# A change to a kernel

A Trainium2 kernel in raw Bass. Each change is traced through the code before it is run; then its result is given, and at the end why.

## The inputs

From the reference program:

~~~python
kernel_name = 'mk_gnn_resnorm_d4_gnn_r16_3f6014'
~~~

The reference program's inputs, by name, type and shape:

~~~text
x: float32 [1875, 256]
src: int32 [60000]
dst: int32 [60000]
edge_type_2: int32 [60000]
edge_type_8: int32 [60000]
L0_gnn_conv_weights: float32 [8, 4, 256, 64]
L0_gnn_attn_l: float32 [8, 4, 64]
L0_gnn_attn_r: float32 [8, 4, 64]
L0_gnn_h_bias: float32 [256]
L1_gnn_W_rel: float32 [2, 256, 256]
L1_gnn_b_rel: float32 [2, 256]
L1_gnn_W_ih: float32 [1024, 256]
L1_gnn_b_ih: float32 [1024]
L1_gnn_b_hh: float32 [1024]
L1_gnn_W1: float32 [128, 256]
L1_gnn_b1: float32 [128]
L1_gnn_W2: float32 [128, 128]
L1_gnn_b2: float32 [128]
L1_gnn_W3: float32 [256, 128]
L1_gnn_b3: float32 [256]
L2_gnn_W_proj1: float32 [256, 256]
L2_gnn_b_proj1: float32 [256]
L2_gnn_W_l1: float32 [256, 256]
L2_gnn_b_l1: float32 [256]
L2_gnn_W_r1: float32 [256, 256]
L2_gnn_W_proj2: float32 [256, 256]
L2_gnn_b_proj2: float32 [256]
L2_gnn_W_l2: float32 [256, 256]
L2_gnn_b_l2: float32 [256]
L2_gnn_W_r2: float32 [256, 256]
L3_gnn_weight: float32 [256, 256]
L3_gnn_attn_l: float32 [4, 64]
L3_gnn_attn_r: float32 [4, 64]
~~~

## The kernel

This version passes the check below. Parts that the changes do not touch are left out, as marked.

~~~python
import concourse.bass as bass
from concourse import mybir
from contextlib import ExitStack
F32 = mybir.dt.float32
F16 = mybir.dt.float16
BF16 = mybir.dt.bfloat16
I32 = mybir.dt.int32
SP, DVE, PE = mybir.EngineType.SP, mybir.EngineType.DVE, mybir.EngineType.PE
U16 = mybir.dt.uint16
ALU = mybir.AluOpType
ACT = mybir.ActivationFunctionType
AX = mybir.AxisListType
N = 1875
E = 60000
D = 256
P = 128
NT = -(-N // P)
NP = NT * P
NLAST = N - (NT - 1) * P
H = 4
HD = D // H
R8 = 8
R2 = 2
GR = 4
EP = GR * P * P
TILES = -(-E // P)
WIN = 16
WINS = -(-N // WIN)
NW = WINS * WIN
STEPS = E // P + WINS
SH = NT
KW = WIN * SH
PAD_DST = 2047
BIG = 1e30
EPS = 1e-5
Q = 4 * P
FW = D + H
PG = 4
NG = P // PG
OPG = PG // 2 + 1
AU = 32
AS = 8
A_N = (STEPS - AS) // AU
TABS_AT = 10
NFS = 8
SC = -(-STEPS // P)
SFULL = SC - 1
GTAIL = -(-(STEPS - SFULL * P) // PG)
KOW = PG * SC * P
assert SFULL * P <= 512 and PG * P <= 512 and PG * SC * 3 * H <= 512
GB = 7
NGB = TILES // GB
assert NGB * GB == TILES and NGB % 2 == 1
BATCH = 16 * GB
NSLOT = 3
GC_ER, GC_ET, GC_LOOP = 10, 2, 62
LINE = 4
RSTEPS = E // P + NT
RB = 4
RK, PACK = 4, 4096
OPACK = 2 ** 15
assert STEPS % 2 == 0 and AU % 2 == 0 and KW * WINS < OPACK
RBLK = -(-TILES // RB)
RRING = 32
NRB = RRING // RB
RG = 8
RGRP = -(-RSTEPS // RG)
RB8 = 8
ORING = 3
assert NT <= RRING - RB and RRING % RB == 0 and RG == 2 * RB
GROUPS = [(t, min(t + 4, NT)) for t in range(0, NT, 4)]
CW = NW // 4
CN = 3 * P
NC = NP // CN
STRIDE = -(-STEPS // LINE) * LINE
A_SLO, A_KEY, A_DJ, A_IDX, A_WS, A_WI, A_IOT = (STRIDE * i for i in range(7))
A_SEL = 7 * STRIDE
A_F = A_SEL + GR * STEPS
A_SUM = A_F + 4 * Q
A_DG = A_SUM + H * STEPS
A_BIG = A_DG + Q
A_W0 = A_BIG
A_XT0 = A_W0 + 2 * R8 * D
A_FS = A_XT0 + 2 * NP
A_IE = A_DG
A_RING = A_BIG
A_KO = A_RING + 2 * GB * FW
A_OHT = A_KO + 2048
A_ERW = A_OHT + 2048
A_ERS = A_ERW + WINS * 3 * H // 2
A_OH = A_OHT
A_SK = A_OH + AS * (P // 2 + KW)
A_EV = A_ERS
A_ET = A_KO
A_SELT = A_ET + 2 * 4 * P
A_S = A_RING + 4096
A_BA = A_S + H * Q
A_FA = A_ERS
A_CIN, A_CRF, A_CRB = A_SLO, A_WS, A_WS + Q
A_FL = A_DJ
A_NF, A_NL, A_NB = A_SEL + GB * FW, A_F, A_ERS + P * SC * H
assert A_S >= A_RING + 2 * GB * FW
G_EARLY = GR - 1
B_EARLY = -(-G_EARLY * P // GB)
A_OR = 2 * NP
A_TB = A_F + Q
A_DJR = A_F + 3 * Q
A_AL = A_SUM
A_HB = A_AL + H * Q
assert A_SK + 2 * AU <= A_ERS and GB * FW <= GR * STEPS
assert A_TB % LINE == 0 and A_OR + ORING * RG * P <= A_TB and RSTEPS <= Q
A_X = 0
A_XT = A_X + 2 * NP
A_B1 = A_XT + 2 * NP
A_B2 = A_B1 + NT * (D + 2 * H)
A_CH = A_B2 + 2 * NP
A_WT = A_CH + 2 * NW
A_REM = A_WT + 12 * D
A_BI = A_REM + D
A_END = A_BI + 4 * D
MW = 3 * D // 2
A_CNT = A_B1 + NT * MW
A_FB = A_WT - RRING * FW
assert A_FB >= A_HB + D and A_OR >= A_X + NT * D
assert A_CNT + NW <= A_CH and A_B1 + R2 * NT * MW <= A_WT and A_B1 + 12 * CN <= A_CNT
SPAN = (2048 + 1 - (P - 1)) // P - 1
assert A_FS + NFS * 2 * FW <= A_END and A_BA + H * Q <= A_FA and A_FA + H * Q <= A_NB and A_NB + Q <= A_END and A_NF + Q <= A_NL and A_CRB + Q <= A_X + (NT - 1) * D and A_CIN + 2 * Q <= A_FL and A_FL + 2 * Q <= A_WS and A_ERS + P * SC * H <= A_END and A_KO + 3 * KOW // 2 <= A_ERW
def build(nc, rec, x, xT, edge0, w0, a0l, a0r, cols, hrow, wrel, brow, wih, w1, w2, w3, b3, wp1, bp1, wl1, bl1, wr1, wp2, bp2, wl2, bl2, wr2,
          wt3, a3l, a3r, out):
    ctx = ExitStack()
    with ctx:
        sb = lambda n, s, d: ctx.enter_context(nc.sbuf_tensor(n, s, d))
        sem = lambda n: ctx.enter_context(nc.semaphore(n))
        feat_t = nc.dram_tensor("feat_table", (NP * R8, FW), F32).ap()
        rows_t = nc.dram_tensor("edge_rows", (P, TILES * FW), F32).ap()
        er_t = nc.dram_tensor("er_table", (NP * R8, H), F32).ap()
        xt_t = nc.dram_tensor("xt_table", (NP, D + 2 * H), F32).ap()
        sorted_t = nc.dram_tensor("sorted_records", (EP, 4), I32).ap()
        al_t = nc.dram_tensor("al_table", (NP, H), F32).ap()
        AR = sb("arena", [P, A_END], F32)
        ADJ = sb("adjacency", [P, R2, NW * SH], U16)
# ... lines 142 to 151 left out
        GI = sb("gather_idx", [P, 2, GB], I32)
        TCOL = sb("step_tile", [P, SC], F32)
        BC = sb("bias_cols", [P, 32], F32)
        ST = sb("ln_stats", [P, NT, 6], F32)
        MV = sb("ln_mean_var", [P, NT, 2], F32)
        RS = sb("ln_rstd", [P, NT], F32)
        RC = sb("recip_count", [P, NT], F32)
# ... lines 159 to 161 left out
        SCOL = sb("step_times_128", [P, SC], F32)
        NXT = sb("next_tile", [P, GR, 4], I32)
        FLG = sb("unsorted_flag", [P, 1], I32)
        FLF = sb("unsorted_count", [P, 3], F32)
        RD = sb("lane_ends", [P, 2, GR * H], F32)
        BANKS = ctx.enter_context(nc.psum_tensor("bank", [P, 8 * 512], F32))
        PS = [BANKS[:, 512 * i:512 * (i + 1)] for i in range(8)]
        def ar(off, *dims, dt=None):
            n = 1
            for d in dims:
                n *= d
            v = AR[:, off:off + n]
            if len(dims) == 2:
                v = v.rearrange("p (a b) -> p a b", b=dims[1])
            elif len(dims) == 3:
                v = v.rearrange("p (a b c) -> p a b c", b=dims[1], c=dims[2])
            return v
        EARLY = ADJ[:, :, :].rearrange("p r k -> p (r k)").bitcast(F32)
        RL = EARLY[:, 0:4 * Q].bitcast(I32)
        RLv = RL.rearrange("p (n f) -> p n f", f=4)
        LI = EARLY[:, 4 * Q:5 * Q].bitcast(I32)
        LJ = EARLY[:, 5 * Q:6 * Q].bitcast(I32)
        IDm = EARLY[:, 7 * Q:8 * Q]
        AT = EARLY[:, 8 * Q:8 * Q + 4 * Q * 2].rearrange("p (a n) -> p a n", a=2)
        TMP = EARLY[:, 16 * Q:20 * Q]
        VL = EARLY[:, 20 * Q:20 * Q + 128].rearrange("p (k n) -> p k n", k=2)
        ELS = EARLY[:, 21 * Q:21 * Q + NT * 64].rearrange("p (t n) -> p t n", n=64)
        SB0 = 24 * Q
        DT = EARLY[:, SB0:SB0 + Q]
        DLO, DHI = EARLY[:, SB0 + Q:SB0 + 2 * Q], EARLY[:, SB0 + 2 * Q:SB0 + 3 * Q]
        RT = EARLY[:, SB0 + 3 * Q:SB0 + 7 * Q].bitcast(I32)
        LD = EARLY[:, SB0 + 7 * Q:SB0 + 8 * Q]
# ... lines 194 to 196 left out
        CUR = EARLY[:, SB0 + 10 * Q + 16:SB0 + 10 * Q + 32]
        TOT = EARLY[:, SB0 + 10 * Q + 32:SB0 + 10 * Q + 48]
        RNK = EARLY[:, SB0 + 10 * Q + 48:SB0 + 10 * Q + 52]
        POS = EARLY[:, SB0 + 10 * Q + 52:SB0 + 10 * Q + 53].bitcast(I32)
        RS4 = EARLY[:, SB0 + 10 * Q + 56:SB0 + 10 * Q + 60].bitcast(I32)
        NTL = GR * P
        CMR = EARLY[:, SB0:SB0 + Q].bitcast(F16)[:, 0:RSTEPS]
        WSR = EARLY[:, SB0 + Q:SB0 + Q + RSTEPS]
        IDR = EARLY[:, SB0 + 2 * Q:SB0 + 2 * Q + RSTEPS]
        IDI = EARLY[:, SB0 + 3 * Q:SB0 + 3 * Q + RSTEPS].bitcast(I32)
        SELR = EARLY[:, 53 * Q:53 * Q + GR * RSTEPS // 2].bitcast(F16).rearrange("p (g s) -> p g s", g=GR)
        SEL16 = EARLY[:, 50 * Q:50 * Q + GR * STEPS // 2].bitcast(F16).rearrange("p (g s) -> p g s", g=GR)
        FL16 = EARLY[:, SB0 + 4 * Q:SB0 + 4 * Q + 3 * Q // 2].bitcast(F16).rearrange("p (f n) -> p f n", f=3)
        SLO, KEY, DJ, IDX, WS, IOT = (ar(o, STEPS) for o in (A_SLO, A_KEY, A_DJ, A_IDX, A_WS, A_IOT))
        OFF = ar(A_WI, STEPS // 2).bitcast(I32)
        WSI = ar(A_WS, STEPS).bitcast(I32)
        WSI2 = WSI.rearrange("p (n k) -> p n k", k=2)
        SEL = ar(A_SEL, GR, STEPS)
        Fl = ar(A_F, 4, Q)
        DST = Fl[:, 2, :].rearrange("p (g e) -> p g e", g=GR)
        SUM = ar(A_SUM, Q, H)
        AL = ar(A_AL, Q, H)
        DJR = ar(A_DJR, RSTEPS)
        RTAB = ar(A_TB, RSTEPS).bitcast(I32)
        HB = ar(A_HB, D)
        OHR = ar(A_OR, ORING, RG * P)
        DG = EARLY[:, 43 * Q:44 * Q]
        LKEY = EARLY[:, 44 * Q:44 * Q + GR * (P + 1)].rearrange("p (g e) -> p g e", g=GR)
        KEY16 = EARLY[:, 47 * Q:47 * Q + SC * P // 2].bitcast(F16).rearrange("p (c e) -> p c e", e=P)
        OFFP = EARLY[:, 45 * Q + 8:45 * Q + 8 + P * SC].bitcast(I32)
        ERF = EARLY[:, 48 * Q:48 * Q + WINS * H].rearrange("p (w h) -> p w h", h=H)
        ERG = EARLY[:, 49 * Q:49 * Q + WINS * H].rearrange("p (w h) -> p w h", h=H)
        OHS = [AR[:, A_OH + k * (P // 2 + KW):A_OH + k * (P // 2 + KW) + P // 2].bitcast(F16) for k in range(AS)]
        OHK = [AR[:, A_OH + k * (P // 2 + KW) + P // 2:A_OH + (k + 1) * (P // 2 + KW)].bitcast(F16) for k in range(AS)]
        EV = [AR[:, A_EV + k * KW:A_EV + (k + 1) * KW].bitcast(U16).rearrange("p (r k) -> p r k", r=R2) for k in range(AS)]
        W0 = ar(A_W0, 2, R8 * D)
        XT0 = ar(A_XT0, 2, NP)
        FS = ar(A_FS, NFS, 2 * FW).rearrange("p k (r d) -> p k r d", d=FW)
        IE = ar(A_IE, Q).bitcast(I32)
        SLOT = [ar(o, GB, FW) for o in (A_RING, A_RING + GB * FW, A_SEL)]
        KO = [AR[:, A_KO + k * KOW // 2:A_KO + (k + 1) * KOW // 2].bitcast(F16) for k in range(3)]
        ERW = AR[:, A_ERW:A_ERS].bitcast(BF16)
        ERWv = ERW.rearrange("p (w q h) -> p w q h", q=3, h=H)
        ERS, ERSf = AR[:, A_ERS:A_ERS + P * SC * H].rearrange("p (a c h) -> p a c h", c=SC, h=H), ar(A_ERS, P * SC * H)
        ET, SELT = ar(A_ET, 2, 4 * P), ar(A_SELT, 2, 4 * P)
        S, FA, BA = ar(A_S, H, Q), ar(A_FA, H, Q), ar(A_BA, H, Q)
        FL = ar(A_FL, 2, Q)
        NF, NL, NB, CRF, CRB = (ar(o, Q)[0:H, :] for o in (A_NF, A_NL, A_NB, A_CRF, A_CRB))
        CIF, CIB = (ar(A_CIN + Q * j, Q)[0:H, :] for j in range(2))
        UNR = EARLY[0:H, 43 * Q:44 * Q]
        FB, FBf = ar(A_FB, RRING, FW), ar(A_FB, RRING * FW)
        SK = ar(A_SK, 2, AU)
        SLO_KEY = ar(A_SLO, 2, STRIDE)
        X, XT = ar(A_X, NT, D), ar(A_XT, 2, NP)
        B1, B2 = ar(A_B1, NT, D), ar(A_B2, NT, D)
        MT = [AR[:, A_B1 + MW * i:A_B1 + MW * (i + 1)] for i in range(R2 * NT)]
        CNTS = ar(A_CNT, NW)
        def parts(i):
            return [MT[i].bitcast(BF16)[:, D * q:D * (q + 1)] for q in range(3)]
        WIDE = [AR[:, A_B1 + D * i:A_B1 + D * (i + 1)] for i in range(R2 * NT)]
        def chunk(at, k, wide):
            if wide:
                return AR[:, at[1] + k * NW:at[1] + (k + 1) * NW]
            return AR[:, at[0] + k * NW // 2:at[0] + (k + 1) * NW // 2].bitcast(F16)
        REM = ar(A_REM, D)
        CH1, CH2 = (A_XT + 2 * NP - NW, A_B1 + R2 * NT * D), (A_CH, A_CH)
        CNTX = ar(A_XT, NW)
# ... lines 264 to 268 left out
        CH = ar(A_CH, 2, NW)
        HC = [ar(A_WT + 1024 + k * 2 * CN, 2, CN) for k in range(2)]
        WREL = ar(A_WT, 2 * R2, D).rearrange("p (k r) n -> p k r n", k=2)
        WIH = ar(A_WT + 1024, 2, 3 * D)
# ... lines 273 to 277 left out
        BROW = ar(A_BI, 4 * D)
        BPF = AR[:, A_BI:A_BI + 2 * D].bitcast(BF16)
        BP = BPF.rearrange("p (b n) -> p b n", n=D)
        BHI, BMID, BLO = (AR[:, A_CH + 2 * D * j:A_CH + 2 * D * (j + 1)].bitcast(BF16) for j in range(3))
        BREM = ar(A_CH + 6 * D, 4 * D)
        GT = ar(A_B1, 6, CN)
        CC, HN, X1, X2 = ar(A_B1 + 6 * CN, 2, CN), ar(A_B1 + 8 * CN, 2, CN), ar(A_B1 + 10 * CN, CN), ar(A_B1 + 11 * CN, CN)
        names = """bias_ready turn_cols kb_mm ld_rec ld_w0 ld_xt ld_at ld_e3 consts fields idx_mm idx_ev vl_done tab_mm tab_ev tab_st feat_mm
            feat_ev diag_done bc_mm sel_free collected cmp_done ws_mm selr_ready djr_mm sel_ready fld_mm fld_ev steps_done a_oh a_mm a_ev a_add
            pool_link lane_mm lane_ev flags_in flags_mm tail_ready tail_mm cin_ready cin_mm exp_ready exp_done
            alpha_ready als_mm als_ev r_oh r_wgt r_mm ld_hb ld_x ld_bc ld_wt1 ht_ready ht_add
            var_ready std_ready ln_done xt_mm xt_eva xt_evd h_mm h_ev m_mm m_ev chunk_ready chunk_used agg_eva
# ... lines 290 to 295 left out
        g_done = [sem(f"scores_gathered{i}") for i in range(NSLOT)]
        row_dma = [sem(f"row_buffer_moved{i}") for i in range(NRB)]
        fs_all = [16 * len(range(k, 4 * NT, NFS)) for k in range(NFS)]
        g3 = [sem(f"rows_gathered{i}") for i in range(len(GROUPS))]
        r_st = [sem(f"rows_stored{i}") for i in range(NSLOT)]
        REL = S3.rearrange("p a b -> p (a b)")[0:1, 0:RBLK - NRB].bitcast(I32)
        def offsets(engine, step, n, most, table=OFF):
            return nc.values_load_multi_w_load_instructions(
                table[0:1, bass.ds(step, n)],
                engines=[engine], min_val=0, max_val=most,
                skip_runtime_bounds_check_because="window and tile numbers of the walk stay in range for any sorted edges")[1]
        def kc_total(n):
            return PG // 2 * n + min(n, GTAIL)
        block = ctx.enter_context(nc.Block())
        @block.sync
        def _(sp):
            sp.dma_start(RL.rearrange("p (g n) -> p g n", g=GR),
# ... lines 313 to 327 left out
            def store_scores():
                sp.wait_ge(s["tab_ev"], 2)
                sp.dma_start(er_t.rearrange("(t p r) h -> p t (r h)", p=P, r=R8), ELS[:, :, 32:64]).then_inc(s["er_st"], 16)
            for i in range(NT * 4):
                if i == 0:
                    store_scores()
                sp.wait_ge(s["feat_ev"], i + 1)
                sp.wait_ge(s["tab_st"], i + 1)
                c, k = i % 4, i % NFS
                sp.dma_start(ftr[i // 4, :, 2 * c:2 * c + 2, :], FS[:, k, :, :]).then_inc(row_dma[k], 16)
            rows_b = rows_t.rearrange("p (t d) -> p t d", d=FW)
            for b in range(NGB):
                k = b % NSLOT
                sp.wait_ge(g_done[k], BATCH * (b // NSLOT + 1))
                sp.dma_start(rows_b[:, GB * b:GB * (b + 1), :], SLOT[k]).then_inc(r_st[k], 16)
            for k in range(NSLOT):
                sp.wait_ge(r_st[k], 16 * ((NGB + NSLOT - 1 - k) // NSLOT))
            sp.dma_start(HB[0:1, :], hrow).then_inc(s["ld_hb"], 16)
            def first_weights():
                for r in range(R2):
                    sp.dma_start(WREL[:, :, r, :], wrel[r, :, :].rearrange("(k p) n -> p k n", k=2)).then_inc(s["ld_wt1"], 16)
                for i, b in enumerate((brow[0:1, :], brow[1:2, :], b3)):
                    sp.dma_start(BROW[0:3, D * i:D * (i + 1)], b.broadcast_to([3, D])).then_inc(s["ld_wt1"], 16)
            def load_x():
                sp.wait_ge(s["a_add"], STEPS + 1)
                sp.wait_ge(s["ht_ready"], 1)
                sp.dma_start(X[:, 0:NT - 1, :], x[0:(NT - 1) * P, :].rearrange("(t p) d -> p t d", p=P)).then_inc(s["ld_x"], 16)
                sp.dma_start(X[0:NLAST, NT - 1, :], x[(NT - 1) * P:N, :]).then_inc(s["ld_x"], 16)
            for b in range(RBLK):
                t0, t1 = RB * b, min(RB * (b + 1), TILES)
                if b == 0:
                    sp.wait_ge(s["collected"], NGB)
                if b == (A_S - A_FB) // (RB * FW):
                    sp.wait_ge(s["als_mm"], H)
                if b >= NRB:
# ... lines 363 to 400 left out
        def _(pool):
            g = nc.gpsimd
            g.memset(ident[:, :], 0.0).then_inc(s["pool_link"], 1)
            g.memset(ones[:, :], 1.0)
            g.memset(ones16[:, :], 1.0)
            pool.wait_ge(s["pool_link"], 1)
            g.affine_select(out=ident[:, :], in_=ident[:, :], compare_op=ALU.not_equal, fill=1.0, base=0,
                            pattern=[[-1, P]], channel_multiplier=1)
            g.memset(ident16[:, :], 0.0).then_inc(s["pool_link"], 1)
            pool.wait_ge(s["pool_link"], 2)
            g.affine_select(out=ident16[:, :], in_=ident16[:, :], compare_op=ALU.not_equal, fill=1.0, base=0,
                            pattern=[[-1, P]], channel_multiplier=1)
            g.iota(iota128[:, :], pattern=[[1, P]], base=0, channel_multiplier=0, allow_small_or_imprecise_dtypes=True)
            g.iota(iota480[:, :], pattern=[[1, R2 * KW]], base=0, channel_multiplier=0, allow_small_or_imprecise_dtypes=True)
            g.iota(iota16[:, :], pattern=[[1, WIN]], base=0, channel_multiplier=0, allow_small_or_imprecise_dtypes=True)
            g.iota(IOT, pattern=[[1, STEPS]], base=0, channel_multiplier=0, allow_small_or_imprecise_dtypes=True)
            g.iota(pcol[:, :], pattern=[[P, GR]], base=0, channel_multiplier=1, allow_small_or_imprecise_dtypes=True)
            g.iota(w16col[:, :], pattern=[[0, 1]], base=0, channel_multiplier=WIN, allow_small_or_imprecise_dtypes=True)\
             .then_inc(s["consts"], 1)
            pool.wait_ge(s["flag_ready"], 1)
            unsorted = pool.value_load(FLG[0:1, 0:1], min_val=0, max_val=EP)
            with pool.If(unsorted >= 1):
                g.memset(TRI, 1.0).then_inc(s["srt_t"], 1)
                g.memset(TRIT, 1.0).then_inc(s["srt_t"], 1)
                pool.wait_ge(s["srt_t"], 2)
                g.affine_select(out=TRI, in_=TRI, compare_op=ALU.is_gt, fill=0.0, base=0,
                                pattern=[[-1, P]], channel_multiplier=1)
                g.affine_select(out=TRIT, in_=TRIT, compare_op=ALU.is_gt, fill=0.0, base=0,
                                pattern=[[1, P]], channel_multiplier=-1).then_inc(s["srt_tv"], 1)
                with pool.Fori(0, NTL) as i:
                    pool.wait_ge(s["srt_e"], i + 1)
                    pool.sem_inc(s["pool_gate"], 1)
                    g.indirect_dma_start(out=sorted_t, out_offset=bass.IndirectOffsetOnAxis(ap=POS, axis=0),
                                         in_=RS4, in_offset=None).then_inc(s["srt_put"], 16)
                pool.wait_ge(s["srt_put"], 16 * NTL)
                pool.dma_start(RL.rearrange("p (g n) -> p g n", g=GR),
                               sorted_t.rearrange("(g t e) f -> t g (e f)", g=GR, t=P)).then_inc(s["ld_sorted"], 16)
            pool.wait_ge(s["er_st"], 16)
            pool.dma_start(ERF, er_t[0:NW * R8, :].rearrange("(w c) h -> c w h", c=P)).then_inc(s["er_ld"], 16)
            g.memset(SUM[:, TILES:Q, :], 0.0).then_inc(s["pool_link"], 1)
            pool.wait_ge(s["idx_ev"], 1)
            for k in range(NFS):
                pool.wait_ge(row_dma[k], fs_all[k])
            pool.wait_ge(s["sel_free"], 1)
            for b in range(NGB):
                k = b % NSLOT
                if b >= NSLOT:
                    pool.wait_ge(r_st[k], 16 * (b // NSLOT))
                    pool.wait_ge(s["collected"], b - NSLOT + 1)
                for j in range(GB):
                    g.indirect_dma_start(out=SLOT[k][:, j, :], out_offset=None, in_=feat_t,
                                         in_offset=bass.IndirectOffsetOnAxis(ap=IE[:, GB * b + j:GB * b + j + 1], axis=0))\
                     .then_inc(g_done[k], 16)
            pool.wait_ge(s["ld_e3"], 16)
            pool.wait_ge(s["t_st"], 32 * len(GROUPS))
            for t in range(NT):
                g.indirect_dma_start(out=AG3[:, t, :], out_offset=None, in_=al_t,
                                     in_offset=bass.IndirectOffsetOnAxis(ap=E3[:, 0, t:t + 1], axis=0)).then_inc(g3[t // 4], 16)
                g.indirect_dma_start(out=G3[:, t, :], out_offset=None, in_=xt_t,
                                     in_offset=bass.IndirectOffsetOnAxis(ap=E3[:, 1, t:t + 1], axis=0)).then_inc(g3[t // 4], 16)
        @block.scalar
        def _(act):
            a = nc.scalar
            def row_scores(i):
                c, k = i % 4, i % NFS
                a.activation(FS[:, k, :, D:FW], ELS[:, i // 4, 8 * c:8 * c + 8].rearrange("p (r h) -> p r h", h=H), ACT.Copy).then_inc(s["tab_st"], 1)
            for i in range(NT * 4):
                if i == NFS:
# ... lines 469 to 472 left out
                if i >= NFS:
                    act.wait_ge(row_dma[i % NFS], 16 * (i // NFS))
                a.activation(FS[:, i % NFS, :, 0:D], PS[i % 4][:, :].rearrange("p (r d) -> p r d", d=D), ACT.Copy).then_inc(s["feat_ev"], 1)
                if i >= NFS:
                    row_scores(i)
            def collect(b):
                act.wait_ge(g_done[b % NSLOT], BATCH * (b // NSLOT + 1))
                a.activation(SUM[:, GB * b:GB * (b + 1), :], SLOT[b % NSLOT][:, :, D:FW], ACT.Copy).then_inc(s["collected"], 1)
            ZN = NW * SH * R2 // 2
            Z0 = 44 * Q
            ZW = Z0 // NG
            def zero(lo, hi):
                return a.activation(EARLY[:, lo:hi], ones[:, 0:1].to_broadcast([P, hi - lo]), ACT.Copy, scale=0.0)
# ... lines 486 to 490 left out
            for g in range(NG):
                if g >= 3:
                    act.wait_ge(s["er_mm"], g - 2)
                for j in range(PG // 2, PG):
                    act.wait_ge(s["kb_mm"], PG * g + j + 1)
                    a.activation(KO[g % 3][:, 512 * j:512 * j + SFULL * P], PS[j][:, 0:SFULL * P], ACT.Copy).then_inc(s["kc_ev"], 1)
                if g < GTAIL:
                    a.activation(KO[g % 3][:, PG * 512:PG * 512 + PG * P], PS[6 + g % 2][:, 0:PG * P], ACT.Copy)\
                     .then_inc(s["kc_ev"], 1)
                zero(ZW * g, ZW * (g + 1))
                if g % 3 == 0 and g:
                    collect(g // 3 - 1)
            act.wait_ge(s["er_mm"], NG)
            for c in range(SC):
                act.wait_ge(s["et_mm"], c + 1)
                if c >= 2:
                    act.wait_ge(s["sc_mm"], c - 1)
                n = min(P, STEPS - P * c)
                a.activation(ET[0:n, c % 2, :], PS[4 + c % 2][0:n, :], ACT.Copy).then_inc(s["et_ev"], 1)
                z = Z0 + (ZN - Z0) // SC * c
                cleared = zero(z, z + (ZN - Z0) // SC if c < SC - 1 else ZN)
                if c % 2:
                    collect(GC_ER + c // 2)
            cleared.then_inc(s["a_add"], 1)
            def a_evac(i, st):
                act.wait_ge(s["a_mm"], i * AU + (st + 1))
                a.activation(EV[st % AS].rearrange("p r k -> p (r k)"), PS[4 + st % 4][:, 0:R2 * KW], ACT.Copy)\
                 .then_inc(s["a_ev"], 1)
            for st in range(AS):
                a_evac(0, st)
            got = GC_ER + GC_ET
            for n in range(A_N):
                for u in range(AU):
                    a_evac(n, AS + u)
                    due = GC_ER + GC_ET + (GC_LOOP - GC_ER - GC_ET) * (AU * n + u + 1) // (A_N * AU)
                    while got < due:
                        collect(got)
                        got += 1
            for st in range(AS + A_N * AU, STEPS):
                a_evac(0, st)
            for b in range(got, B_EARLY):
                collect(b)
            for g in range(GR):
                if g == G_EARLY:
                    for b in range(max(got, B_EARLY), NGB):
                        collect(b)
                act.wait_ge(s["lane_mm"], g + 1)
                a.activation(S[:, :, P * g:P * (g + 1)], PS[g][:, :].rearrange("p (h e) -> p h e", h=H), ACT.Copy)\
                 .then_inc(s["lane_ev"], 1)
# ... lines 540 to 542 left out
            for h in range(H):
                act.wait_ge(s["als_mm"], h + 1)
                a.activation(AL[:, :, h], PS[h][:, :], ACT.Copy).then_inc(s["als_ev"], 1)
            def ln_sqrt(n):
                act.wait_ge(s["var_ready"], n)
                a.activation(RS[:, :], MV[:, :, 1], ACT.Sqrt).then_inc(s["std_ready"], 1)
            def xt_evac(n):
                for q in range(4):
                    act.wait_ge(s["xt_mm"], 8 * n + 2 * q + 1)
                    w = min(512, NP - 512 * q)
                    a.activation(XT[:, 0, 512 * q:512 * q + w], PS[2 * q][:, 0:w], ACT.Copy).then_inc(s["xt_eva"], 1)
            ln_sqrt(1)
            xt_evac(0)
            act.wait_ge(s["ld_bc"], 16)
            def message(n, bank, wide):
                dst = WIDE[n % (R2 * NT)] if wide else parts(n % (R2 * NT))[0]
                a.activation(dst, PS[bank][:, 0:D], ACT.Relu).then_inc(s["hi_ready"], 1)
            def messages1(wide):
# ... lines 561 to 574 left out
                for c in range(R2 * SH):
# ... lines 576 to 578 left out
                    a.activation(chunk(CH1, c % 2, wide), ADJ[:, r, :].rearrange("p (n s) -> p n s", s=SH)[:, :, sh],
                                 ACT.Copy).then_inc(s["chunk_ready"], 1)
            act.wait_ge(s["flag_ready"], 2)
            large = act.value_load(FLG[0:1, 0:1], min_val=0, max_val=P)
# ... lines 583 to 586 left out
            def agg_evac(dst, total):
                act.wait_ge(s["chunk_used"], total)
                for j in range(4):
                    a.activation(dst[:, 1, CW * j:CW * (j + 1)], PS[4 + j][:, 0:CW], ACT.Copy).then_inc(s["agg_eva"], 1)
            agg_evac(XT, R2 * SH)
            funcs = (ACT.Sigmoid, ACT.Sigmoid, ACT.Tanh, ACT.Tanh, ACT.Sigmoid, ACT.Sigmoid)
# ... lines 593 to 606 left out
            for v in range(2):
                def messages2(wide):
                    def cast(c):
                        if c >= 2:
                            act.wait_ge(s["chunk_used"], (R2 + v) * SH + c - 1)
                        a.activation(chunk(CH2, c % 2, wide), ADJ[:, 0, :].rearrange("p (n s) -> p n s", s=SH)[:, :, c],
                                     ACT.Copy).then_inc(s["chunk_ready"], 1)
                    for t in range(NT):
                        act.wait_ge(s["p_mm"], NT * v + t + 1)
# ... lines 616 to 631 left out
            for t in range(NT):
                act.wait_ge(s["t_mm"], t + 1)
                a.activation(XT3[:, t, :], PS[t % 4][:, 0:D + 2 * H], ACT.Copy).then_inc(s["t_ev"], 1)
            for q, (t0, t1) in enumerate(GROUPS):
                act.wait_ge(s["s3_ready"], q + 1)
# ... lines 637 to 640 left out
        def _(dve):
            v = nc.vector
            chain = [0]
            def link(ins):
                chain[0] += 1
                ins.then_inc(s["dve_link"], 1)
                dve.wait_ge(s["dve_link"], chain[0])
            LDv = LD.rearrange("p (g e) -> p g e", g=GR)
            LIf = EARLY[:, 7 * Q:8 * Q].rearrange("p (g e) -> p g e", g=GR)
            def sort_records():
                n = [0]
                def slink(ins):
                    n[0] += 1
                    ins.then_inc(s["srt_link"], 1)
                    dve.wait_ge(s["srt_link"], n[0])
# ... lines 656 to 681 left out
                K = 3
# ... lines 683 to 757 left out
            CMP = TMP[:, 0:STEPS // 2 + 1].bitcast(F16)[:, 0:STEPS]
            v.tensor_scalar(CMP, IOT, cnt[:, 1:2], None, ALU.is_ge).then_inc(s["cmp_done"], 1)
# ... lines 760 to 772 left out
            v.tensor_copy(FL16.rearrange("p f n -> p (f n)"), Fl[:, 0:3, :].rearrange("p f n -> p (f n)")).then_inc(s["sel_ready"], 1)
            dve.wait_ge(s["fld_mm"], 1)
            v.tensor_copy(SLO[:, 0:512], PS[4][:, :])
            v.tensor_copy(SLO[:, 512:STEPS], PS[5][:, 0:STEPS - 512]).then_inc(s["fld_ev"], 1)
# ... lines 777 to 796 left out
            v.scalar_tensor_tensor(RTAB, IDI, float(FW * PACK), WSR, ALU.mult, ALU.add).then_inc(s["steps_done"], 1)
# ... lines 798 to 810 left out
            v.scalar_tensor_tensor(DJR, WSR, -float(P) / D, PS[4][:, 0:RSTEPS], ALU.mult, ALU.add).then_inc(s["sel_free"], 1)
# ... lines 812 to 835 left out
            def rest_of_links(k):
                if k == 0:
                    v.memset(NB[:, Q - 1:Q], 0.0)
                    link(v.tensor_tensor(NB[:, 0:Q - 1], UNR[:, 0:Q - 1], NL[:, 1:Q], ALU.mult))
                else:
                    row = (NB, NL)[k - 1]
                    link(v.tensor_scalar(row, row, -1.0, BIG, ALU.add, ALU.mult))
# ... lines 843 to 851 left out
            def compare(g):
                for j in range(PG // 2):
                    dve.wait_ge(s["kb_mm"], PG * g + j + 1)
                    v.tensor_scalar(KO[g % 3][:, 512 * j:512 * j + SFULL * P], PS[j][:, 0:SFULL * P], pcol[:, 0:1], None, ALU.is_equal)\
                     .then_inc(s["oht"], 1)
                dve.wait_ge(s["kc_ev"], kc_total(g + 1))
                half = KO[g % 3][:, PG // 2 * 512:KOW if g < GTAIL else PG * SFULL * P]
                v.tensor_scalar(half, half, pcol[:, 0:1], None, ALU.is_equal).then_inc(s["oht"], 1)
            def sum_parts(g):
                dve.wait_ge(s["er_mm"], g + 1)
                n = PG * SC
                v.tensor_reduce(ERSf[:, n * H * g:n * H * (g + 1)],
                                PS[4 + g % 2][:, 0:n * 3 * H].rearrange("p (s q h) -> p s h q", q=3, h=H), AX.X, ALU.add)\
                 .then_inc(s["er_red"], 1)
# ... lines 866 to 872 left out
            for c in range(SC):
                n = min(P, STEPS - P * c)
                if c >= 2:
                    dve.wait_ge(s["sc_mm"], c - 1)
                v.tensor_scalar(SELT[0:n, c % 2, :], IOT[0:n, 0:Q], TCOL[0:n, c:c + 1], None, ALU.is_equal).then_inc(s["selt"], 1)
            link(v.tensor_scalar(WSI, WS, float(KW), None, ALU.mult))
            link(v.tensor_single_scalar(OFF, WSI2[:, :, 1], 15, ALU.logical_shift_left))
            link(v.tensor_tensor(OFF, OFF, WSI2[:, :, 0], ALU.bitwise_or))
            def pair_offsets(step, n):
                low = KW * (WINS - 1)
                pairs = offsets(DVE, step, n // 2, low * (OPACK + 1))
                at = []
                for pair in pairs:
                    for half in (pair & (OPACK - 1), pair >> 15):
                        at.append(nc.s_assert_within(half, 0, low, skip_runtime_bounds_check_because="a window's number times its width"))
                return at
            def onehots(st, lo, key):
                v.tensor_scalar(OHS[st % AS], iota128[:, :], lo, None, ALU.is_equal)
                v.tensor_scalar(OHK[st % AS], iota480[:, :], key, None, ALU.is_equal).then_inc(s["a_oh"], 1)
            def add_step(i, st, off):
                dve.wait_ge(s["a_ev"], i * AU + (st + 1))
                dve.wait_ge(s["a_add"], i * AU + (st + 1))
                dst = ADJ[:, :, bass.ds(off, KW)]
                v.tensor_tensor(dst, dst, EV[st % AS], ALU.add).then_inc(s["a_add"], 1)
            dve.wait_ge(s["a_add"], 1)
            def step_cols(st):
                return SLO[:, st:st + 1], KEY[:, st:st + 1]
            for st in range(AS):
                onehots(st, *step_cols(st))
            with dve.Fori(0, A_N) as i:
                offs = pair_offsets(i * (AU // 2), AU)
                dve.wait_ge(s["a_oh"], i * AU + AS)
                v.tensor_copy(SK, SLO_KEY[:, :, bass.ds(i * AU + AS, AU)]).then_inc(s["turn_cols"], 1)
                dve.wait_ge(s["turn_cols"], i + 1)
                for u in range(AU):
# ... lines 908 to 910 left out
            for st in range(A_N * AU, STEPS):
                add_step(0, st, offs[st - A_N * AU])
                if st + AS < STEPS:
                    onehots(AS + st, *step_cols(AS + st))
            dve.wait_ge(s["a_add"], STEPS + 1)
            v.memset(X[:, NT - 1, :], 0.0).then_inc(s["ht_ready"], 1)
            flat = lambda ap: ap.rearrange("p h n -> p (h n)")
# ... lines 918 to 920 left out
            def scan(dst, src, back, ops, heads, lo, hi):
                rev = (lambda ap: ap[:, ::-1]) if back else (lambda ap: ap)
                for h in heads:
                    ins = v.tensor_tensor_scan(rev(dst[:, h, P * lo:P * hi]), rev(FL[:, back, P * lo:P * hi]),
                                               rev(src[:, h, P * lo:P * hi]), -BIG if ops[0] == ALU.add else 0.0, *ops)
                return ins
# ... lines 927 to 966 left out
            def weigh(b):
                t0, t1 = RB * b, min(RB * (b + 1), TILES)
                dve.wait_ge(row_dma[b % NRB], fs_all[b % NRB] + 16 * (b // NRB + 1))
                q = RB * (b % NRB)
                rows = FB[:, q:q + t1 - t0, 0:D].rearrange("p t (h d) -> p t h d", h=H)
                al = AL[:, t0:t1, :].rearrange("p t (h a) -> p t h a", a=1).to_broadcast([P, t1 - t0, H, HD])
                v.tensor_tensor(rows, rows, al, ALU.mult).then_inc(s["r_wgt"], 1)
            def places(i):
                n = min(RG, RSTEPS - RG * i)
                if i >= ORING:
                    dve.wait_ge(s["r_mm"], RG * (i - ORING + 1))
                v.tensor_tensor(OHR[:, i % ORING, 0:n * P].rearrange("p (s j) -> p s j", j=P),
                                iota128[:, :].rearrange("p (a j) -> p a j", a=1).to_broadcast([P, n, P]),
                                DJR[:, RG * i:RG * i + n].rearrange("p (s a) -> p s a", a=1).to_broadcast([P, n, P]),
                                ALU.is_equal).then_inc(s["r_oh"], 1)
            dve.wait_ge(s["alpha_ready"], H)
            for k in range(NSLOT):
                dve.wait_ge(r_st[k], 16 * ((NGB + NSLOT - 1 - k) // NSLOT))
            for i in range(RGRP):
                places(i)
                if i == 0:
# ... lines 988 to 1023 left out
            def xt_evac(n):
                for q in range(4):
                    dve.wait_ge(s["xt_mm"], 8 * n + 2 * q + 2)
                    w = min(512, NP - 512 * q)
                    v.tensor_copy(XT[:, 1, 512 * q:512 * q + w], PS[2 * q + 1][:, 0:w]).then_inc(s["xt_evd"], 1)
            def bias_parts(n):
                row = lambda ap: ap[0:3, 0:n * D]
                part = lambda q: ident[0:3, q:q + 1]
                link(v.tensor_copy(row(BHI), row(BROW)))
                link(v.tensor_tensor(row(BREM), row(BROW), row(BHI), ALU.subtract))
                link(v.tensor_copy(row(BMID), row(BREM)))
                link(v.tensor_tensor(row(BLO), row(BREM), row(BMID), ALU.subtract))
                link(v.tensor_scalar(row(BPF), row(BHI), part(0), None, ALU.mult))
                link(v.scalar_tensor_tensor(row(BPF), row(BMID), part(1), row(BPF), ALU.mult, ALU.add))
                v.scalar_tensor_tensor(row(BPF), row(BLO), part(2), row(BPF), ALU.mult, ALU.add).then_inc(s["bias_ready"], 1)
                dve.wait_ge(s["bias_ready"], n - 2)
# ... lines 1040 to 1043 left out
            def rest(n, slot, bank, done, before):
                hi, mid, lo = parts(slot)
                dve.wait_ge(s["hi_ready"], n + 1)
                if before:
                    dve.wait_ge(done, before)
                link(v.scalar_tensor_tensor(REM, PS[bank][:, 0:D], 0.0, hi, ALU.max, ALU.subtract))
                link(v.tensor_copy(mid, REM))
                v.tensor_tensor(lo, REM, mid, ALU.subtract).then_inc(done, 1)
            def no_rest(n, done):
                dve.wait_ge(s["hi_ready"], n + 1)
                dve.sem_inc(s["dve_link"], 2)
                dve.sem_inc(done, 1)
# ... lines 1056 to 1063 left out
            def agg_evac(dst, total):
                dve.wait_ge(s["chunk_used"], total)
                for j in range(4):
                    v.tensor_copy(dst[:, 0, CW * j:CW * (j + 1)], PS[j][:, 0:CW])
                v.memset(dst[:, :, NW:NP], 0.0).then_inc(s["agg_evd"], 1)
# ... lines 1069 to 1184 left out
        def _(pe):
# ... lines 1186 to 1215 left out
            def score_tables():
                pe.wait_ge(s["vl_done"], 4)
                for t in range(NT):
                    for k in range(2):
                        ins = mm(PS[6 + t // 8][:, 64 * (t % 8):64 * (t % 8 + 1)], XT0[:, k, P * t:P * (t + 1)],
                                 VL[:, k, :], start=(k == 0), stop=(k == 1))
                ins.then_inc(s["tab_mm"], 1)
            def last_destinations():
                pe.wait_ge(s["diag_done"], 1)
                pe.wait_ge(s["idx_ev"], 1)
                mm(PS[4][:, :], ones[:, :], DG, start=True, stop=True).then_inc(s["bc_mm"], 1)
            def windows_begun():
                pe.wait_ge(s["tab_ev"], 2)
                pe.wait_ge(s["cmp_done"], 1)
                CMP = TMP[:, 0:STEPS // 2 + 1].bitcast(F16)[:, 0:STEPS]
                mm(PS[5][:, :], ones16[:, :], CMP[:, 0:512], start=True, stop=True)
                mm(PS[6][:, 0:STEPS - 512], ones16[:, :], CMP[:, 512:STEPS], start=True, stop=True)
                mm(PS[7][:, 0:RSTEPS], ones16[:, :], CMR, start=True, stop=True).then_inc(s["ws_mm"], 1)
            def select(lhs, b0):
                for (bank, lo, hi) in ((b0, 0, 512), (b0 + 1, 512, STEPS)):
                    for g in range(GR):
                        ins = mm(PS[bank][:, 0:hi - lo], lhs(g), SEL16[:, g, lo:hi], start=(g == 0), stop=(g == GR - 1))
                return ins
            def step_field(n, f):
                if n == 0:
                    pe.wait_ge(s["sel_ready"], 1)
                if n >= 2:
                    pe.wait_ge(s["fld_ev"], n - 1)
                select(lambda g: FL16[:, f, P * g:P * (g + 1)], 4 + 2 * (n % 2)).then_inc(s["fld_mm"], 1)
            def step_keys(c):
                pe.wait_ge(s["fld_ev"], 2)
                if c >= 2:
                    pe.wait_ge(s["key_ev"], c - 1)
                n = min(P, STEPS - P * c)
                for g in range(GR):
                    ins = mm(PS[6 + c % 2][0:n, 0:P + 1], SEL[:, g, P * c:P * c + n], LKEY[:, g, :],
                             start=(g == 0), stop=(g == GR - 1))
                ins.then_inc(s["key_mm"], 1)
            def row_places():
                pe.wait_ge(s["selr_ready"], 1)
                pe.wait_ge(s["steps_done"], 1)
                for g in range(GR):
                    ins = mm(PS[4][:, 0:RSTEPS], FL16[:, 2, P * g:P * (g + 1)], SELR[:, g, :], start=(g == 0), stop=(g == GR - 1))
                ins.then_inc(s["djr_mm"], 1)
            between = {TABS_AT: score_tables, 16: last_destinations, 19: windows_begun, 22: lambda: step_field(0, 0),
                       24: lambda: step_field(1, 2), 27: lambda: step_field(2, 1)}
# ... lines 1262 to 1265 left out
            for i in range(4 * NT):
# ... lines 1267 to 1269 left out
                if i >= 4:
                    pe.wait_ge(s["feat_ev"], i - 3)
                for k in range(2):
                    ins = mm(PS[c][:, :], XT0[:, k, P * t:P * (t + 1)], W0[:, k, 512 * c:512 * (c + 1)],
# ... lines 1274 to 1279 left out
            ins.then_inc(s["flags_mm"], 1)
            pe.wait_ge(s["steps_done"], 1)
            pe.wait_ge(s["erw_ready"], 1)
            pe.wait_ge(s["key_ev"], SC)
            pe.wait_ge(s["feat_ev"], NT * 4)
            def broadcast_keys(g):
                for j in range(PG):
# ... lines 1287 to 1298 left out
            def er_group(g):
                offs = offsets(PE, PG * SC * g, PG * SC, 3 * H * (WINS - 1), OFFP)
                pe.wait_ge(s["oht"], OPG * (g + 1))
                if g >= 2:
                    pe.wait_ge(s["er_red"], g - 1)
                for j in range(PG):
                    for c in range(SC if g < GTAIL else SFULL):
                        k = SC * j + c
                        lo = 512 * j + P * c if c < SFULL else 512 * PG + P * j
                        ins = mm(PS[4 + g % 2][:, 3 * H * k:3 * H * (k + 1)], KO[g % 3][:, lo:lo + P],
                                 ERW[:, bass.ds(offs[k], 3 * H)], start=True, stop=True)
                ins.then_inc(s["er_mm"], 1)
# ... lines 1311 to 1316 left out
            def step_transposes(c):
                n = min(P, STEPS - P * c)
                if c >= 2:
                    pe.wait_ge(s["et_ev"], c - 1)
                for h in range(H):
                    ins = tr(PS[4 + c % 2][0:n, P * h:P * (h + 1)], ERS[:, 0:n, c, h], ident[:, :])
                ins.then_inc(s["et_mm"], 1)
            step_transposes(0)
            for c in range(SC):
# ... lines 1326 to 1330 left out
                for g in range(GR):
                    ins = mm(PS[g][:, :], SELT[0:n, c % 2, P * g:P * (g + 1)], ET[0:n, c % 2, :], start=(c == 0), stop=False)
                ins.then_inc(s["sc_mm"], 1)
            pe.wait_ge(s["steps_done"], 1)
            def count(i, st):
                pe.wait_ge(s["a_oh"], i * AU + (st + 1))
                if st >= 4:
                    pe.wait_ge(s["a_ev"], i * AU + (st - 3))
                mm(PS[4 + st % 4][:, 0:R2 * KW], OHS[st % AS], OHK[st % AS], start=True, stop=True).then_inc(s["a_mm"], 1)
            for st in range(AS):
                count(0, st)
            with pe.Fori(0, A_N) as i:
                for u in range(AU):
                    count(i, AS + u)
            for st in range(AS + A_N * AU, STEPS):
                count(0, st)
            pe.wait_ge(s["collected"], B_EARLY)
            pe.wait_ge(s["pool_link"], 3)
            for g in range(GR):
                if g == G_EARLY:
                    pe.wait_ge(s["collected"], NGB)
                for h in range(H):
                    ins = mm(PS[g][:, P * h:P * (h + 1)], SUM[:, P * g:P * (g + 1), h], ident[:, :],
                             start=False, stop=(h == H - 1))
                ins.then_inc(s["lane_mm"], 1)
            pe.wait_ge(s["a_ev"], STEPS)
            for n in range(2):
                for i, (src, e, bank) in enumerate(((FA, P - 1, 5), (BA, 0, 4))):
# ... lines 1359 to 1368 left out
            def bias_rows(t):
                mm(BANKS[:, D * t:D * (t + 1)], ones[0:1, :], HB[0:1, :], start=(t % 2 == 0), stop=False, skip_group_check=True)
# ... lines 1371 to 1396 left out
            def transpose_x(n, src, ready, before):
                for q in range(4):
                    pe.wait_ge(ready, before + q + 1)
                    for k in range(2):
                        for j in range(min(4, NT - 4 * q)):
                            ins = tr(PS[2 * q + k][:, P * j:P * (j + 1)], src[:, 4 * q + j, P * k:P * (k + 1)], ident[:, :])
                        ins.then_inc(s["xt_mm"], 1)
                pe.wait_ge(s["xt_eva"], 4 * (n + 1))
                pe.wait_ge(s["xt_evd"], 4 * (n + 1))
# ... lines 1406 to 1409 left out
            def hidden(i):
                r, c = i // NC, i % NC
                if i >= 2:
                    pe.wait_ge(s["h_ev"], 2 * (i - 1))
                for fo in range(2):
                    for k in range(2):
                        ins = mm(PS[2 * (i % 2) + fo][:, 0:CN], WREL[:, k, r, P * fo:P * (fo + 1)],
                                 XT[:, k, CN * c:CN * (c + 1)], start=(k == 0), stop=(k == 1))
                    ins.then_inc(s["h_mm"], 1)
# ... lines 1419 to 1435 left out
                def products(wide):
                    for c in range(n):
                        pe.wait_ge(s["chunk_ready"], first + c + 1)
                        ch = chunk(at, c % 2, wide)
                        ms = [WIDE[c]] if wide else parts(c)
                        for q, m in enumerate(ms):
                            for fo in range(2):
                                for j in range(4):
                                    ins = mm(PS[4 * fo + j][:, 0:CW], m[:, P * fo:P * (fo + 1)], ch[:, CW * j:CW * (j + 1)],
                                             start=(c == 0 and q == 0), stop=(c == n - 1 and q == len(ms) - 1))
                        ins.then_inc(s["chunk_used"], 1)
# ... lines 1447 to 1454 left out
            def gates(c):
                for j in range(6):
                    if c:
                        pe.wait_ge(s["gate_ev"], 6 * c - 5 + j)
                    for k in range(2):
                        ins = mm(PS[j][:, 0:CN], WIH[:, k, P * j:P * (j + 1)], XT[:, k, CN * c:CN * (c + 1)],
                                 start=(k == 0), stop=(k == 1))
                    ins.then_inc(s["gate_mm"], 1)
# ... lines 1463 to 1553 left out
def kernel(**inputs):
    import concourse.bacc as bacc
    from concourse.bass_utils import run_bass_kernel_spmd as run
    nc = bacc.Bacc("TRN2", target_bir_lowering=False, num_devices=1)
    arrays, args = {}, []
    for name, a in layout(inputs):
        arrays["in_" + name] = a
        args.append(nc.dram_tensor("in_" + name, a.shape, mybir.dt.from_np(a.dtype), kind="ExternalInput").ap())
    args.append(nc.dram_tensor("out_0", (N, D), F32, kind="ExternalOutput").ap())
    build(nc, *args)
    r = run(nc, [arrays], core_ids=[0])
    return r.results[0]["out_0"]
~~~

## The check

Each version is built for the chip and then run in the instruction-level simulator with its race detector on. The run must end, and the outputs must be finite and agree with the reference within bounds. A version can fail by a data race, a semaphore race, a deadlock, NaN or inf, wrong values, a read of memory that it has not written, or a refusal by the build. The simulator fills memory that was never written with NaN and refuses most reads of bytes that still belong to an earlier tile.

## Change 1, to the kernel above

~~~diff
--- before.py
+++ after.py
@@ -53,7 +53,6 @@
 assert NGB * GB == TILES and NGB % 2 == 1
 BATCH = 16 * GB
 NSLOT = 3
-GC_ER, GC_ET, GC_LOOP = 10, 2, 62
 LINE = 4
 RSTEPS = E // P + NT
 RB = 4
@@ -283,7 +282,7 @@
         GT = ar(A_B1, 6, CN)
         CC, HN, X1, X2 = ar(A_B1 + 6 * CN, 2, CN), ar(A_B1 + 8 * CN, 2, CN), ar(A_B1 + 10 * CN, CN), ar(A_B1 + 11 * CN, CN)
         names = """bias_ready turn_cols kb_mm ld_rec ld_w0 ld_xt ld_at ld_e3 consts fields idx_mm idx_ev vl_done tab_mm tab_ev tab_st feat_mm
-            feat_ev diag_done bc_mm sel_free collected cmp_done ws_mm selr_ready djr_mm sel_ready fld_mm fld_ev steps_done a_oh a_mm a_ev a_add
+            feat_ev diag_done bc_mm sel_free cmp_done ws_mm selr_ready djr_mm sel_ready fld_mm fld_ev steps_done a_oh a_mm a_ev a_add
             pool_link lane_mm lane_ev flags_in flags_mm tail_ready tail_mm cin_ready cin_mm exp_ready exp_done
             alpha_ready als_mm als_ev r_oh r_wgt r_mm ld_hb ld_x ld_bc ld_wt1 ht_ready ht_add
             var_ready std_ready ln_done xt_mm xt_eva xt_evd h_mm h_ev m_mm m_ev chunk_ready chunk_used agg_eva
@@ -298,6 +297,7 @@
         fs_all = [16 * len(range(k, 4 * NT, NFS)) for k in range(NFS)]
         g3 = [sem(f"rows_gathered{i}") for i in range(len(GROUPS))]
         r_st = [sem(f"rows_stored{i}") for i in range(NSLOT)]
+        sc_cp = [sem(f"scores_copied{i}") for i in range(2)]
         REL = S3.rearrange("p a b -> p (a b)")[0:1, 0:RBLK - NRB].bitcast(I32)
         def offsets(engine, step, n, most, table=OFF):
             return nc.values_load_multi_w_load_instructions(
@@ -339,6 +339,7 @@
             for b in range(NGB):
                 k = b % NSLOT
                 sp.wait_ge(g_done[k], BATCH * (b // NSLOT + 1))
+                sp.dma_start(SUM[:, GB * b:GB * (b + 1), :], SLOT[k][:, :, D:FW]).then_inc(sc_cp[b >= B_EARLY], 16)
                 sp.dma_start(rows_b[:, GB * b:GB * (b + 1), :], SLOT[k]).then_inc(r_st[k], 16)
             for k in range(NSLOT):
                 sp.wait_ge(r_st[k], 16 * ((NGB + NSLOT - 1 - k) // NSLOT))
@@ -356,7 +357,7 @@
             for b in range(RBLK):
                 t0, t1 = RB * b, min(RB * (b + 1), TILES)
                 if b == 0:
-                    sp.wait_ge(s["collected"], NGB)
+                    sp.wait_ge(sc_cp[1], 16 * (NGB - B_EARLY))
                 if b == (A_S - A_FB) // (RB * FW):
                     sp.wait_ge(s["als_mm"], H)
                 if b >= NRB:
@@ -446,7 +447,7 @@
                 k = b % NSLOT
                 if b >= NSLOT:
                     pool.wait_ge(r_st[k], 16 * (b // NSLOT))
-                    pool.wait_ge(s["collected"], b - NSLOT + 1)
+                    pool.wait_ge(sc_cp[b - NSLOT >= B_EARLY], 16 * (b - NSLOT + 1 - (B_EARLY if b - NSLOT >= B_EARLY else 0)))
                 for j in range(GB):
                     g.indirect_dma_start(out=SLOT[k][:, j, :], out_offset=None, in_=feat_t,
                                          in_offset=bass.IndirectOffsetOnAxis(ap=IE[:, GB * b + j:GB * b + j + 1], axis=0))\
@@ -475,9 +476,6 @@
                 a.activation(FS[:, i % NFS, :, 0:D], PS[i % 4][:, :].rearrange("p (r d) -> p r d", d=D), ACT.Copy).then_inc(s["feat_ev"], 1)
                 if i >= NFS:
                     row_scores(i)
-            def collect(b):
-                act.wait_ge(g_done[b % NSLOT], BATCH * (b // NSLOT + 1))
-                a.activation(SUM[:, GB * b:GB * (b + 1), :], SLOT[b % NSLOT][:, :, D:FW], ACT.Copy).then_inc(s["collected"], 1)
             ZN = NW * SH * R2 // 2
             Z0 = 44 * Q
             ZW = Z0 // NG
@@ -498,8 +496,6 @@
                     a.activation(KO[g % 3][:, PG * 512:PG * 512 + PG * P], PS[6 + g % 2][:, 0:PG * P], ACT.Copy)\
                      .then_inc(s["kc_ev"], 1)
                 zero(ZW * g, ZW * (g + 1))
-                if g % 3 == 0 and g:
-                    collect(g // 3 - 1)
             act.wait_ge(s["er_mm"], NG)
             for c in range(SC):
                 act.wait_ge(s["et_mm"], c + 1)
@@ -509,8 +505,6 @@
                 a.activation(ET[0:n, c % 2, :], PS[4 + c % 2][0:n, :], ACT.Copy).then_inc(s["et_ev"], 1)
                 z = Z0 + (ZN - Z0) // SC * c
                 cleared = zero(z, z + (ZN - Z0) // SC if c < SC - 1 else ZN)
-                if c % 2:
-                    collect(GC_ER + c // 2)
             cleared.then_inc(s["a_add"], 1)
             def a_evac(i, st):
                 act.wait_ge(s["a_mm"], i * AU + (st + 1))
@@ -518,22 +512,12 @@
                  .then_inc(s["a_ev"], 1)
             for st in range(AS):
                 a_evac(0, st)
-            got = GC_ER + GC_ET
             for n in range(A_N):
                 for u in range(AU):
                     a_evac(n, AS + u)
-                    due = GC_ER + GC_ET + (GC_LOOP - GC_ER - GC_ET) * (AU * n + u + 1) // (A_N * AU)
-                    while got < due:
-                        collect(got)
-                        got += 1
             for st in range(AS + A_N * AU, STEPS):
                 a_evac(0, st)
-            for b in range(got, B_EARLY):
-                collect(b)
             for g in range(GR):
-                if g == G_EARLY:
-                    for b in range(max(got, B_EARLY), NGB):
-                        collect(b)
                 act.wait_ge(s["lane_mm"], g + 1)
                 a.activation(S[:, :, P * g:P * (g + 1)], PS[g][:, :].rearrange("p (h e) -> p h e", h=H), ACT.Copy)\
                  .then_inc(s["lane_ev"], 1)
@@ -1344,11 +1328,11 @@
                     count(i, AS + u)
             for st in range(AS + A_N * AU, STEPS):
                 count(0, st)
-            pe.wait_ge(s["collected"], B_EARLY)
+            pe.wait_ge(sc_cp[0], 16 * B_EARLY)
             pe.wait_ge(s["pool_link"], 3)
             for g in range(GR):
                 if g == G_EARLY:
-                    pe.wait_ge(s["collected"], NGB)
+                    pe.wait_ge(sc_cp[1], 16 * (NGB - B_EARLY))
                 for h in range(H):
                     ins = mm(PS[g][:, P * h:P * (h + 1)], SUM[:, P * g:P * (g + 1), h], ident[:, :],
                              start=False, stop=(h == H - 1))
~~~

### Trace

1. The diff, in order.
 - `GC_ER, GC_ET, GC_LOOP` is deleted; these were constants of the ScalarE schedule.
 - `collected` leaves the names list.
 - `sc_cp`, a list of two semaphores, is added.
 - The sync queue gains a DMA from `SLOT[k][:, :, D:FW]` to `SUM[:, GB*b:GB*(b+1), :]`, adding 16 to `sc_cp[b >= B_EARLY]`, just before the row store.
 - The sync queue's `b == 0` wait becomes `sc_cp[1]` at `16 * (NGB - B_EARLY)`.
 - The Pool gather's reuse wait becomes a count on `sc_cp`.
 - ScalarE loses `collect` and all five call sites.
 - TensorE's two waits before the lane transposes now use `sc_cp[0]` and `sc_cp[1]`.

2. Constants. TILES is ceil(60000/128) = 469, so NGB is 469/7 = 67. G_EARLY is 3, and B_EARLY is ceil(384/7) = 55. Batches 0 to 54 add to `sc_cp[0]`, 880 in total. Batches 55 to 66 add to `sc_cp[1]`, 12 batches and 192 in total. `False` and `True` index the list as 0 and 1. FW is 260.

3. Is the new DMA legal? Source and destination are both SBUF, both fp32, both [128, 7, 4]. The source steps 260 elements and the destination steps 4, with a contiguous last dim of 4. Partitions come from dim 0. The last batch ends at tile 469, inside Q = 512. The sync queue needs neither a cast nor a transpose. Each run is 16 bytes, 7 per partition, far under 65,535 descriptors per engine. This closes as legal.

4. Are the source bytes written before the DMA reads them? `sp.wait_ge(g_done[k], BATCH * (b // NSLOT + 1))` stands directly in front. BATCH is 112, seven gathers of 16. For b = 0, the wait is 112 on `g_done[0]`. The next batch on that slot is b = 3, whose gathers Pool issues only after `r_st[0]` reaches 16, and the sync queue issues that store after passing the 112. So 112 is reached only with all seven gathers landed. For b = 66, slot 0, the wait is 112*23, again the whole total to that point. That read is ordered after its writes.

5. Who else touches the destination? Pool clears `SUM[:, TILES:Q, :]`, columns 469 to 511, disjoint from 0 to 468. `AL` shares A_SUM, but ScalarE writes it after `als_mm`, downstream of the lane transposes, which read `SUM` after both `sc_cp` totals. The new write can start earlier than `collect` did, right after the first gather, but the printed overlays that start at A_SUM are only `SUM` and `AL`. The vector engine's unprinted lines are not guessed at. On the printed lines this closes.

6. TensorE's waits. `pe.wait_ge(sc_cp[0], 16 * B_EARLY)` asks 880, the full total of that semaphore. Only all 55 copies landed give it. Groups 0 to 2 read columns 0 to 383, and batch 54 covers 378 to 384. At `g == G_EARLY` the wait is 192, the full total of `sc_cp[1]`. The sync queue's wait before its row reloads is also 192. Each can be met in only one way, so these close.

7. The removed ScalarE block. Each `collect` carried a wait on `g_done` and an increment of `collected`; its printed waiters are Pool, sync and TensorE, all replaced. `cleared.then_inc(s["a_add"], 1)` stays, on the last `zero`. `a_evac` keeps its own `a_mm` wait. ScalarE no longer touches `SLOT` or `SUM` before `AL`. Could ScalarE have supplied progress someone needs? The sync queue now issues the copies itself after `g_done`, and Pool waits on them for b - 3, so no cycle appears: batch 3 needs copy 0 and store 0, which need gather 0 only.

8. Pool's reuse wait, by hand. For b = 3: `r_st[0] >= 16`, then `sc_cp[0] >= 16`. For b = 4: `r_st[1] >= 16`, then `sc_cp[0] >= 32`. For b = 30: `sc_cp[0] >= 448`. For b = 57: b - 3 = 54, `sc_cp[0] >= 880`. For b = 58: b - 3 = 55, `sc_cp[1] >= 16`. For b = 66: b - 3 = 63, `sc_cp[1] >= 144`.
 The intended meaning at b = 3 is that copy 0 has landed and slot 0 may be overwritten. Can the 16 come from elsewhere?

9. What is in flight at that time? Pool issues batches 0, 1 and 2 with no reuse wait, since `if b >= NSLOT` is false. The sync queue passes `g_done[0]`, issues copy 0 and store 0, then waits only on `g_done[1]`, issues copy 1 and store 1, and then the same for batch 2. Between copy 0 and copy 1 there is no wait on `sc_cp[0]`. So copies 0, 1 and 2 may all be outstanding, all adding to `sc_cp[0]`.
 Each copy adds its 16 as contributions from engines that finish independently. The Trainium skill's page on DMA says completion is not FIFO per issuing engine, and that with two DMAs in flight on one semaphore a wait for 16·(k+1) can pass before DMA k has landed, because the later DMA's early increments fill the count. It asks for one semaphore per in-flight slot.
 So `sc_cp[0] >= 16` at b = 3 can be met by a mixture of copies 0 and 1, with part of copy 0 still reading slot 0.

10. Does the neighbouring wait save it? `pool.wait_ge(r_st[k], 16 * (b // NSLOT))` says store 0 has completed, and store 0 follows copy 0 on the same queue. The skill's strongly ordered increment might suggest that per engine the earlier DMA is done. But the engine count of each DMA and its semaphore increments are separate, and the two-DMA rule of that page grants no ordering beyond the completion semaphore of the DMA in question. More directly, the `sc_cp[0]` wait itself counts increments of different DMAs, with no wait on `sc_cp[0]` between them. The same holds at b = 30, with copies 27, 28 and 29 able to be outstanding for a wait of 448, and at b = 58 with copies 55 to 57 on `sc_cp[1]`.
 By contrast `g_done` and `r_st` are split per slot, so each such wait has one possible set of increments. The new pair is split by early and late, which serves TensorE only.

11. Weighing. Legality, destination overlay, totals and deadlock close. The remaining fault is the intermediate count on a shared DMA semaphore, present on the first reuse trip b = 3 and nearly every later one. Its consequence would be a gather overwriting score columns still being read, which is a data race, but the ambiguous wait comes first and does not depend on timing of bytes. The forecast is a semaphore race at Pool's wait on `sc_cp[0]`.

Verdict before the run: it fails with a semaphore race (chance of passing: 10 in 100).

### Result

The version failed with a data race.

~~~text
RaceCondition: Single-core race (core 0)
WRITE(arena) without proper synchronization with prior op READ(arena) which is PE instruction #976, but this WRITE is only synchronized with PE instructions through #207. The current op is SDMA packets on HWDGE queue of SP (qSPDynamicHW) engines 0,1,2,3,4,5,6,7,8,9,10,11,12,13,14,15 (#207 on engine 0).
Prior Instruction I-14923 :  PE Matmult out=[dt.float32@bank_set+2048:[[4096, 128], [1, 12]]] in=[dt.bfloat16@arena_set:R[PE_tmp_14921][[47216, 128], [1, 12]], dt.float16@arena_set+30008:[[47216, 128], [1, 128]]] start_tensor_calc=True stop_tensor_calc=True tile_size=(128, 128) tile_position=(0, 0) 
Current Instruction I-466 :  SP DMACopy out=[dt.float32@arena_set+14056:[[23608, 128], [1, 1040]]] in=[dt.float32@edge_rows_set+3120:[[121940, 128], [1, 1040]]] queue=qSPDynamicHW mode=Copy oob_is_err=True cce_op=AluOpType.bypass single_packet=False ant_dge_precooked=True  update:S[row_buffer_moved3]+=16
~~~

## Trying a fix

The write is the `b == 3` row load: 3120 = 12 * FW, buffer 3, arena 14056 to 15095. The prior read is PE #976, an `er_group` matmul on `KO[0]`, whose A_KO is 15004 (30008 halves). The current DMA knows PE only through #207. Formerly `collected` at NGB came from ScalarE after its `er_mm` and `lane_mm` waits; the changed `b == 0` wait on `sc_cp[1]` proves only copies. Blocks 0 to 3 lack the later `als_mm` wait, so a lane-stage wait must go here. `lane_ev` at G_EARLY restores ScalarE's point before its last collects. Separately, steps 9 and 10 are right that copies in flight share `sc_cp`; one semaphore per slot mends that in Pool, TensorE and sync.

~~~diff
--- before.py
+++ after.py
@@ -298,5 +298,5 @@
         g3 = [sem(f"rows_gathered{i}") for i in range(len(GROUPS))]
         r_st = [sem(f"rows_stored{i}") for i in range(NSLOT)]
-        sc_cp = [sem(f"scores_copied{i}") for i in range(2)]
+        sc_cp = [sem(f"scores_copied{i}") for i in range(NSLOT)]
         REL = S3.rearrange("p a b -> p (a b)")[0:1, 0:RBLK - NRB].bitcast(I32)
         def offsets(engine, step, n, most, table=OFF):
@@ -340,5 +340,5 @@
                 k = b % NSLOT
                 sp.wait_ge(g_done[k], BATCH * (b // NSLOT + 1))
-                sp.dma_start(SUM[:, GB * b:GB * (b + 1), :], SLOT[k][:, :, D:FW]).then_inc(sc_cp[b >= B_EARLY], 16)
+                sp.dma_start(SUM[:, GB * b:GB * (b + 1), :], SLOT[k][:, :, D:FW]).then_inc(sc_cp[k], 16)
                 sp.dma_start(rows_b[:, GB * b:GB * (b + 1), :], SLOT[k]).then_inc(r_st[k], 16)
             for k in range(NSLOT):
@@ -358,5 +358,7 @@
                 t0, t1 = RB * b, min(RB * (b + 1), TILES)
                 if b == 0:
-                    sp.wait_ge(sc_cp[1], 16 * (NGB - B_EARLY))
+                    for slot in range(NSLOT):
+                        sp.wait_ge(sc_cp[slot], 16 * len(range(slot, NGB, NSLOT)))
+                    sp.wait_ge(s["lane_ev"], G_EARLY)
                 if b == (A_S - A_FB) // (RB * FW):
                     sp.wait_ge(s["als_mm"], H)
@@ -448,5 +450,5 @@
                 if b >= NSLOT:
                     pool.wait_ge(r_st[k], 16 * (b // NSLOT))
-                    pool.wait_ge(sc_cp[b - NSLOT >= B_EARLY], 16 * (b - NSLOT + 1 - (B_EARLY if b - NSLOT >= B_EARLY else 0)))
+                    pool.wait_ge(sc_cp[k], 16 * (b // NSLOT))
                 for j in range(GB):
                     g.indirect_dma_start(out=SLOT[k][:, j, :], out_offset=None, in_=feat_t,
@@ -1329,9 +1331,11 @@
             for st in range(AS + A_N * AU, STEPS):
                 count(0, st)
-            pe.wait_ge(sc_cp[0], 16 * B_EARLY)
+            for slot in range(NSLOT):
+                pe.wait_ge(sc_cp[slot], 16 * len(range(slot, B_EARLY, NSLOT)))
             pe.wait_ge(s["pool_link"], 3)
             for g in range(GR):
                 if g == G_EARLY:
-                    pe.wait_ge(sc_cp[1], 16 * (NGB - B_EARLY))
+                    for slot in range(NSLOT):
+                        pe.wait_ge(sc_cp[slot], 16 * len(range(slot, NGB, NSLOT)))
                 for h in range(H):
                     ins = mm(PS[g][:, P * h:P * (h + 1)], SUM[:, P * g:P * (g + 1), h], ident[:, :],
~~~

`lane_ev` follows every `KO` and `ET` read on TensorE, so the first four row loads start after them; no lane work printed needs a row load, so no cycle arises. Per-slot counts are 19, 18, 18 early and 23, 22, 22 in all; a copy beyond them is issued only after Pool waited for the counted ones. Risks are one more semaphore and an overlay in left-out lines that `collected` had also ordered. These look small. Chance of passing: 84 in 100.

The patched version passed the check.

The pass confirms that the two parts together clear the check; no run tested the `sc_cp` split alone, and the patched version was not run on a chip. The patch cures the fault with more order than needed. "so a lane-stage wait must go here" is false: `sc_mm` at SC also follows every `KO` and `ET` read. Waiting for `lane_ev` gives up any overlap of the first four row loads with the counting steps.

## Why change 1 failed

A wait orders whatever its producer had itself waited for, which follows here from the code. ScalarE made the last `collected` increment behind `act.wait_ge(s["er_mm"], NG)`, the `a_mm` waits and three `lane_mm` waits. The copies that replace it wait for their gathers, and on the printed lines no gather waits for an `er_group` matmul.

A chip is exposed: the overview page calls unsynchronized concurrent access a real hazard. How often it would strike is not run.

The trace in hindsight. Step 6 went wrong: "The sync queue's wait before its row reloads is also 192. Each can be met in only one way, so these close." It asked what satisfies the wait, not what the old wait had ordered. Step 7 looked for lost progress and `SLOT`/`SUM` accesses, and counted waiters as replaced, without following `collected` back through `er_mm`. The printed `A_FB`, `A_KO` and the `als_mm` guard at b = 4 show that b = 3 reaches `KO[0]` unguarded.

Step 9 is right that copies on `sc_cp[0]` can overlap, and the DMA page warns against that count. Step 10 dismissed too much: that page says the increment lands after every earlier write from the same SDMA engine, so `r_st[k]`, at its full count, likely protects the slot. The report does not name that wait. Step 11 was wrong to call this count the remaining fault and to forecast a semaphore race at it: the run stopped on a data race at the sync queue's reload. The patched version has one `sc_cp` per slot, and a slot's next copy comes only after Pool's wait for the one before.

To carry over. When a wait is moved to a semaphore of another producer, list for each old waiter what the old producer had already waited for, and check that every later read or write of the waiter which relied on that order is still ordered.
